# A change to a kernel

A Trainium2 kernel in raw Bass. Each change is traced through the code before it is run; then its result is given, and at the end why.

## The inputs

The reference program's inputs, by name, type and shape:

~~~text
x: float32 [8, 30, 30, 512]
L0_conv_w_q: float32 [512, 512]
L0_conv_b_q: float32 [512]
L0_conv_w_k: float32 [512, 512]
L0_conv_b_k: float32 [512]
L0_conv_w_v: float32 [512, 512]
L0_conv_b_v: float32 [512]
L0_conv_w_o: float32 [512, 512]
L0_conv_b_o: float32 [512]
L0_conv_dist_bias: float32 [60, 8]
L0_conv_dir_bias: float32 [16, 8]
L0_conv_ln1_g: float32 [512]
L0_conv_ln1_b: float32 [512]
L0_conv_w1: float32 [512, 2048]
L0_conv_b1: float32 [2048]
L0_conv_w2: float32 [2048, 512]
L0_conv_b2: float32 [512]
L0_conv_ln2_g: float32 [512]
L0_conv_ln2_b: float32 [512]
~~~

## The kernel

This version passes the check below. Parts that the changes do not touch are left out, as marked.

~~~python
from contextlib import ExitStack
import concourse.bass as bass
from concourse import mybir
F32 = mybir.dt.float32
F32R = mybir.dt.float32r
I32 = mybir.dt.int32
ALU = mybir.AluOpType
ACT = mybir.ActivationFunctionType
P = 128
IMAGES, GRID, D = 8, 30, 512
S = GRID * GRID
NH = 8
DK = D // NH
FF = 2048
KC = D // P
PAIRS = NH // 2
# ... lines 17 to 19 left out
ROWS = 4
TILE = ROWS * GRID
TILES = -(-GRID // ROWS)
LAST = S - (TILES - 1) * TILE
SPAD = TILES * TILE
HALF = S // 2
SHIFTS = GRID + ROWS * (TILES - 1) + 2
UROWS, UCOLS = SHIFTS + ROWS - 1, 2 * GRID - 1
WINDOW = SHIFTS * GRID
# ... lines 29 to 35 stand in the diff
        def sem(name):
            return ctx.enter_context(nc.semaphore(name))
        CH = 413
        NCH = UROWS * UCOLS // CH
        assert NCH * CH == UROWS * UCOLS
# ... lines 41 to 58 stand in the diff
            def _(sp):
# ... lines 60 to 89 stand in the diff
                    dve.wait_ge(u_ready, j + 1)
                    nc.vector.tensor_copy(u_sb[:, j * CH:(j + 1) * CH], u_ps[0:NH, j % 4, 0:CH]).then_inc(u_copied, 1)
                n = 0
                for i in range(2):
# ... lines 94 to 104 stand in the diff
                for j in range(NCH):
                    if j >= 4:
# ... lines 107 to 113 stand in the diff
        def ps(name):
# ... lines 115 to 155 stand in the diff
        turned = sem("turned")
# ... lines 157 to 181 stand in the diff
                for counted in from_one:
                    sp.sem_inc(counted, 1)
# ... lines 184 to 295 stand in the diff
                            if t == 0 and c is not None:
                                stage(b, 0, c)
                            if t == 0 and h:
# ... lines 299 to 321 stand in the diff
                    top = (SHIFTS - ROWS + 1 - ROWS * t) * GRID + GRID - 1
                    nc.vector.tensor_tensor_reduce(s1[0:TILE, :, 0:HALF], s1[0:TILE, :, 0:HALF], window(h, TILE, top),
                                                   1.0, -3e38, ALU.add, ALU.max, maxima[:, t:t + 1]).then_inc(maxed, 1)
                def spread_max(b, h):
                    dve.wait_ge(turned, b * NH + (h + 1))
                    a = s1[0:TILES, 0:1, 0:TILE].to_broadcast([TILES, TILES, TILE])
# ... lines 328 to 343 stand in the diff
                            first_max(b, 0, i)
# ... lines 345 to 353 stand in the diff
                                first_max(b, h + 1, before)
                            add_bias(b, h, t)
# ... lines 356 to 387 stand in the diff
                    mm.then_inc(v_ready, 1)
                    for i in between[1:]:
                        first_scores(b, 0, i)
                def first_scores(b, h, t):
# ... lines 392 to 398 stand in the diff
                        pe.wait_ge(maxed, b * STEPS + (TILES * h + t))
                    for n in range(2):
                        mm = nc.tensor.matmul(s1[0:TILE, n, 0:HALF], q_hi2[0:DK, s, t * TILE:(t + 1) * TILE],
                                              k_hilo[0:DK, s, n * HALF:(n + 1) * HALF], start=True, stop=True)
                    mm.then_inc(first_ready, 1)
                def turn_max(b, h):
                    pe.wait_ge(maxed, b * STEPS + TILES * (h + 1))
                    nc.tensor.matmul(s1[0:TILES, 0, 0:TILE], maxima[:, :], ident[:, :], start=True, stop=True)\
                      .then_inc(turned, 1)
                def scores(b, h, t):
                    s, m, i = h % 2, tile_rows(t), TILES * h + t
                    if t == 0:
                        pe.wait_ge(lo_split, b * NH + (h + 2))
                        pe.wait_ge(max_spread, b * NH + (h + 2))
# ... lines 413 to 419 stand in the diff
                                         start=True, stop=False)
                    for n in range(2):
                        q = slice(n * HALF, (n + 1) * HALF)
                        mm = nc.tensor.matmul(st[i % 2][0:m, n, 0:HALF], k_hi1[:, s, t * TILE:t * TILE + m], q_lom[:, s, q],
                                              start=False, stop=True)
# ... lines 425 to 444 stand in the diff
                        if t == TURN_V:
                            turn_max(b, 0)
# ... lines 447 to 453 stand in the diff
                                turn_max(b, h + 1)
                            if before is not N:
                                first_scores(b, h + 1, before)
# ... lines 457 to 462 left out
                            for u in range(2 if t == TILES - 1 else 1 if t and len(late) > PV_LAG else 0):
                                weigh_values(b, *late.pop(0), h + 1, between if not u else N)
                            if t == 1 and c is not None:
# ... lines 466 to 471 stand in the diff
TT = SUB * SUBS
NT = TOKENS // TT
NEWTON = 3
RSQRT_MAGIC = 0x5F3759DF
def feed_forward(nc, dram):
    with ExitStack() as ctx:
        def sb(name, shape, dt=F32):
            return ctx.enter_context(nc.sbuf_tensor(name, shape, dt))
        def ps(name, shape):
            return ctx.enter_context(nc.psum_tensor(name, shape, F32))
        def sem(name):
            return ctx.enter_context(nc.semaphore(name))
# ... lines 484 to 490 left out
        ident = sb("ident2", [SUB, SUB])
# ... lines 492 to 506 left out
        sums = sb("sums_sb", [P, NH * TOKENS // P])
# ... lines 508 to 523 left out
        x_landed = [sem("x_landed_even"), sem("x_landed_odd")]
# ... lines 525 to 559 left out
        with nc.Block() as block:
            @block.sync
            def _(sp):
                def load_context(t, c):
# ... lines 564 to 566 left out
                    sp.sem_inc(sp_passed, 1)
# ... lines 568 to 573 left out
                def load_x(t, u, e):
                    sp.wait_ge(out_stored[e], u * 16)
                    sp.dma_start(res[:, e], dram["x"][bass.ds(t * TT, TT), :].rearrange("(s p) n -> p s n", p=SUB))\
                      .then_inc(x_landed[e], 16)
                def load_weights(n):
                    name, to, begin, end = weights[n]
                    with sp.Fori(begin, end) as k:
                        sp.dma_start(to[1][:, bass.ds(k, 1)].rearrange("p a n -> p (a n)").bitcast(F32),
                                     dram[name][bass.ds(k * P, P), :]).then_inc(weights_landed[n], 16)
                def front(t, u, e):
                    sp.dma_start(sums[:, :], dram["sums"].rearrange("h (a n) -> (h a) n", a=P // NH)).then_inc(sums_landed, 16)
                    load_weights(0)
                    for row, name in ((bo_row, "b_o"), (g1_row, "ln1_g"), (be1_row, "ln1_b"), (g2_row, "ln2_g"),
                                      (be2_row, "ln2_b"), (b2_row, "b2")):
                        sp.dma_start(row[:, :], dram[name].to_broadcast([SUB, D])).then_inc(rows_landed, 16)
                    for col, name in ((b1_col, "b1"), (g1_col, "ln1_g_col"), (be1_col, "ln1_b_col")):
                        sp.dma_start(col[:, :], dram[name]).then_inc(rows_landed, 16)
# ... lines 591 to 619 left out
            def _(pool):
# ... lines 621 to 648 left out
                def first(t, u, e):
                    nc.gpsimd.memset(ident[:, :], 0.0).then_inc(ident_set, 1)
                    pool.wait_ge(ident_set, 1)
                    nc.gpsimd.affine_select(out=ident[:, :], in_=ident[:, :], compare_op=ALU.not_equal, fill=1.0,
                                            base=0, pattern=[[-1, SUB]], channel_multiplier=1).then_inc(ident_set, 1)
# ... lines 654 to 713 left out
            def _(dve):
# ... lines 715 to 748 left out
                def h_lower(t, f):
                    dve.wait_ge(h_hi, t * FC + (f + 1))
                    nc.vector.tensor_tensor(h_t[1][:, f % 2], g[:, f % 2], h_t[0][:, f % 2].bitcast(F32),
                                            ALU.subtract).then_inc(h_split, 1)
# ... lines 753 to 757 left out
                def weights_lower(n):
                    dve.wait_ge(weights_hi, n + 1)
                    _, to, begin, end = weights[n]
                    nc.vector.tensor_tensor(to[1][:, begin:end], to[1][:, begin:end].bitcast(F32),
                                            to[0][:, begin:end].bitcast(F32), ALU.subtract).then_inc(weights_lo, 1)
                def front(t, u, e):
                    dve.wait_ge(sums_landed, 16)
                    nc.vector.reciprocal(sums[:, :], sums[:, :]).then_inc(inverted, 1)
# ... lines 766 to 807 left out
            def _(pe):
                PASSES = ((0, 0), (0, 1), (1, 0))
                def project_out(t, e, s):
# ... lines 811 to 813 left out
                    for k in range(KC):
                        for x, w in PASSES:
                            mm = nc.tensor.matmul(z_ps[0:SUB, s, :], parts_t[e][x][:, k, s * SUB:(s + 1) * SUB], wo[w][:, k, :],
                                                  start=(k + x + w == 0), stop=(k == KC - 1 and x == 1))
                    mm.then_inc(z_ready, 1)
                def turn(t, e, c):
# ... lines 820 to 823 left out
                    for s in range(SUBS):
                        mm = nc.tensor.transpose(z_ps[:, c % SUBS, s * SUB:(s + 1) * SUB], res[:, e, s, c * P:(c + 1) * P],
                                                 ident[:, :])
                    mm.then_inc(turned, 1)
                def widen(t, e, f):
# ... lines 829 to 831 left out
                    for k in range(KC):
                        for x, w in ((0, 0), (1, 0), (0, 1)):
                            mm = nc.tensor.matmul(h_ps[:, f % 2, 0:TT], w1[w][:, k, f * P:(f + 1) * P], parts_t[e][x][:, k, :],
                                                  start=(k + x + w == 0), stop=(k == KC - 1 and w == 1))
                    mm.then_inc(h_ready, 1)
                def narrow(t, f, first_tile):
# ... lines 838 to 842 left out
                    for s in range(SUBS):
                        for x, w in PASSES:
                            mm = nc.tensor.matmul(y_ps[0:SUB, s, :], h_t[x][:, f % 2, s * SUB:(s + 1) * SUB], w2[w][:, f, :],
                                                  start=(f + x + w == 0), stop=(f == FC - 1 and x == 1))
                    mm.then_inc(y_step, 1)
# ... lines 848 to 854 left out
                def body(t, u, e, has_prev, has_next):
                    for f in range(FC):
# ... lines 857 to 863 left out
                        if OUT_AT <= f < OUT_AT + SUBS and has_next:
                            project_out(t + 1, 1 - e, f - OUT_AT)
                    narrow(t, FC - 1, not has_prev)
# ... lines 867 to 877 stand in the diff
    r, c = np.indices((UROWS, UCOLS))
    dh = (GRID + 1 - r).astype(np.float64)
    dw = (GRID - 1 - c).astype(np.float64)
# ... lines 881 to 887 left out
def kernel(**inputs):
# ... lines 889 to 904 left out
        arrays[name + "_col"] = columns(name)
    nc = bacc.Bacc("TRN2", target_bir_lowering=False, num_devices=1)
# ... lines 907 to 912 stand in the diff
    build(nc, dram)
    got = run_bass_kernel_spmd(nc, [arrays], core_ids=[0])
    return got.results[0]["out"].reshape(IMAGES, GRID, GRID, D)
~~~

## The check

Each version is built for the chip and then run in the instruction-level simulator with its race detector on. The run must end, and the outputs must be finite and agree with the reference within bounds. A version can fail by a data race, a semaphore race, a deadlock, NaN or inf, wrong values, a read of memory that it has not written, or a refusal by the build. The simulator fills memory that was never written with NaN and refuses most reads of bytes that still belong to an earlier tile.

## Change 1, to the kernel above

~~~diff
--- before.py
+++ after.py
@@ -29,7 +29,7 @@
 SCALE = DK ** -0.5
 def tile_rows(t):
     return TILE if t < TILES - 1 else LAST
-def prepare_tables(nc, dram, bias, wv_hi, wv_lo):
+def prepare(nc, dram, x_hi, x_lo, v_hi, k_hi1, q_hi2, ident, spread):
     with ExitStack() as ctx:
         def sb(name, shape, dt=F32):
             return ctx.enter_context(nc.sbuf_tensor(name, shape, dt))
@@ -41,18 +41,20 @@
         table = sb("table", [DISTS + DIRS, NH])
         onehot = sb("onehot", [DISTS + DIRS, UROWS * UCOLS])
         u_sb = sb("u_sb", [NH, UROWS * UCOLS])
-        raw = sb("raw", [P, 3, KC, D])
         qk_split = sb("qk_split", [P, PAIRS, 2, 2, KC, P], F32R)
+        wv_split = sb("wv_split", [P, 2, KC, D], F32R)
         u_ps = ctx.enter_context(nc.psum_tensor("u_ps", [P, 4, 512], F32))
         table_landed = sem("table_landed")
-        raw_landed = sem("raw_landed")
+        raw_landed = [sem("wq_landed"), sem("wk_landed"), sem("wv_landed")]
+        first_x_landed = sem("first_x_landed")
         u_ready = sem("u_ready")
         u_copied = sem("u_copied")
         skew_stored = sem("skew_stored")
-        bias_landed = sem("bias_landed")
+        x_hi_done = sem("first_x_hi")
         w_hi_done = sem("w_hi_done")
         w_lo_done = sem("w_lo_done")
-        qk_stored = sem("qk_stored")
+        split_stored = sem("split_stored")
+        constant_step = sem("constant_step")
         u_view = u_sb[:, :].rearrange("h (r c) -> h r c", c=UCOLS)
         with nc.Block() as block:
             @block.sync
@@ -60,30 +62,38 @@
                 sp.dma_start(table[0:DISTS, :], dram["dist_bias"]).then_inc(table_landed, 16)
                 sp.dma_start(table[DISTS:DISTS + DIRS, :], dram["dir_bias"]).then_inc(table_landed, 16)
                 sp.dma_start(onehot[:, :], dram["displacement_onehot"]).then_inc(table_landed, 16)
-                for i, name in enumerate(("w_q", "w_k", "w_v")):
-                    sp.dma_start(raw[:, i], dram[name].rearrange("(k p) n -> p k n", p=P)).then_inc(raw_landed, 16)
+                for i, name in enumerate(("w_q", "w_k")):
+                    for k in range(KC):
+                        sp.dma_start(qk_split[:, :, i, 1, k].bitcast(F32),
+                                     dram[name][k * P:(k + 1) * P, :].rearrange("p (c n) -> p c n", c=PAIRS))\
+                          .then_inc(raw_landed[i], 16)
+                sp.dma_start(wv_split[:, 1].bitcast(F32), dram["w_v"].rearrange("(k p) n -> p k n", p=P)).then_inc(raw_landed[2], 16)
+                with sp.Fori(0, KC) as k:
+                    sp.dma_start(x_lo[:, bass.ds(k, 1)].rearrange("p a n -> p (a n)").bitcast(F32),
+                                 dram["x_t"][bass.ds(k * P, P), 0:S]).then_inc(first_x_landed, 16)
                 sp.wait_ge(u_copied, NCH)
                 for w in range(GRID):
                     sp.dma_start(dram["skew"][:, w].rearrange("h (r c) -> h r c", c=GRID),
                                  u_view[:, :, GRID - 1 - w:2 * GRID - 1 - w]).then_inc(skew_stored, 16)
                 sp.wait_ge(skew_stored, 16 * GRID)
-                for a in range(ROWS):
-                    o = (ROWS - 1 - a) * GRID
-                    sp.dma_start(bias[a * GRID:(a + 1) * GRID, :, :],
-                                 dram["skew"][:, :, o:o + WINDOW].rearrange("h w n -> w h n")).then_inc(bias_landed, 16)
-                sp.wait_ge(bias_landed, 16 * ROWS)
             @block.scalar
             def _(act):
-                act.wait_ge(raw_landed, 48)
                 for i in range(2):
+                    act.wait_ge(raw_landed[i], 16 * KC)
                     for c in range(PAIRS):
-                        nc.scalar.activation(qk_split[:, c, i, 0], raw[:, i, :, c * P:(c + 1) * P],
+                        nc.scalar.activation(qk_split[:, c, i, 0], qk_split[:, c, i, 1].bitcast(F32),
                                              ACT.Copy).then_inc(w_hi_done, 1)
-                nc.scalar.activation(wv_hi[:, :, :], raw[:, 2], ACT.Copy).then_inc(w_hi_done, 1)
-                act.wait_ge(w_lo_done, 2 * PAIRS)
+                act.wait_ge(raw_landed[2], 16)
+                nc.scalar.activation(wv_split[:, 0], wv_split[:, 1].bitcast(F32), ACT.Copy).then_inc(w_hi_done, 1)
+                act.wait_ge(first_x_landed, 16 * KC)
+                for k in range(KC):
+                    nc.scalar.activation(x_hi[:, k], x_lo[:, k].bitcast(F32), ACT.Copy).then_inc(x_hi_done, 1)
+                act.wait_ge(w_lo_done, 2 * PAIRS + 1)
                 act.dma_start(dram["qk_weights"].rearrange("c p n -> p c n"),
-                              qk_split[:, :, :, :, :, :].rearrange("p c i s k n -> p c (i s k n)").bitcast(F32)).then_inc(qk_stored, 16)
-                act.wait_ge(qk_stored, 16)
+                              qk_split[:, :, :, :, :, :].rearrange("p c i s k n -> p c (i s k n)").bitcast(F32)).then_inc(split_stored, 16)
+                act.dma_start(dram["v_weights"], wv_split[:, :, :, :].rearrange("p s k n -> p (s k n)").bitcast(F32))\
+                   .then_inc(split_stored, 16)
+                act.wait_ge(split_stored, 32)
             @block.vector
             def _(dve):
                 for j in range(NCH):
@@ -94,11 +104,32 @@
                     for c in range(PAIRS):
                         n += 1
                         dve.wait_ge(w_hi_done, n)
-                        nc.vector.tensor_tensor(qk_split[:, c, i, 1], raw[:, i, :, c * P:(c + 1) * P],
+                        nc.vector.tensor_tensor(qk_split[:, c, i, 1], qk_split[:, c, i, 1].bitcast(F32),
                                                 qk_split[:, c, i, 0].bitcast(F32), ALU.subtract).then_inc(w_lo_done, 1)
                 dve.wait_ge(w_hi_done, n + 1)
-                nc.vector.tensor_tensor(wv_lo[:, :, :], raw[:, 2], wv_hi[:, :, :].bitcast(F32),
+                nc.vector.tensor_tensor(wv_split[:, 1], wv_split[:, 1].bitcast(F32), wv_split[:, 0].bitcast(F32),
                                         ALU.subtract).then_inc(w_lo_done, 1)
+                for k in range(KC):
+                    dve.wait_ge(x_hi_done, k + 1)
+                    nc.vector.tensor_tensor(x_lo[:, k], x_lo[:, k].bitcast(F32), x_hi[:, k].bitcast(F32), ALU.subtract)
+            @block.gpsimd
+            def _(pool):
+                nc.gpsimd.memset(ident[:, :], 0.0).then_inc(constant_step, 1)
+                nc.gpsimd.memset(spread[:, :, :], -1.0).then_inc(constant_step, 1)
+                pool.wait_ge(constant_step, 2)
+                nc.gpsimd.affine_select(out=ident[:, :], in_=ident[:, :], compare_op=ALU.not_equal, fill=1.0,
+                                        base=0, pattern=[[-1, TILE]], channel_multiplier=1).then_inc(constant_step, 1)
+                flat = spread[:, :, :].rearrange("p a n -> p (a n)")
+                nc.gpsimd.affine_select(out=flat, in_=flat, compare_op=ALU.is_ge, fill=0.0, base=0,
+                                        pattern=[[1, SPAD]], channel_multiplier=-TILE).then_inc(constant_step, 1)
+                pool.wait_ge(constant_step, 4)
+                nc.gpsimd.affine_select(out=flat, in_=flat, compare_op=ALU.is_ge, fill=0.0, base=TILE - 1,
+                                        pattern=[[-1, SPAD]], channel_multiplier=TILE)
+                for t in range(TILES):
+                    nc.gpsimd.memset(v_hi[:, t, :, DK:DK + 1].bitcast(F32), 1.0)
+                nc.gpsimd.memset(q_hi2[:, :, S:SPAD].bitcast(F32), 0.0).then_inc(constant_step, 1)
+                pool.wait_ge(constant_step, 5)
+                nc.gpsimd.memset(k_hi1[DK:DK + TILES, :, :].bitcast(F32), 1.0)
             @block.tensor
             def _(pe):
                 pe.wait_ge(table_landed, 48)
@@ -107,7 +138,7 @@
                         pe.wait_ge(u_copied, j - 3)
                     nc.tensor.matmul(u_ps[0:NH, j % 4, 0:CH], table[:, :], onehot[:, j * CH:(j + 1) * CH],
                                      start=True, stop=True).then_inc(u_ready, 1)
-def attention(nc, dram, bias, wv_hi, wv_lo, images):
+def attention(nc, dram, images, x_hi, x_lo, v_hi, k_hi1, q_hi2, ident, spread):
     with ExitStack() as ctx:
         def sb(name, shape, dt=F32):
             return ctx.enter_context(nc.sbuf_tensor(name, shape, dt))
@@ -115,41 +146,40 @@
             return ctx.enter_context(nc.psum_tensor(name, [P, 2, 512], F32))
         def sem(name):
             return ctx.enter_context(nc.semaphore(name))
-        x_raw = sb("x_raw", [P, 2, S])
-        x_hi = sb("x_hi", [P, KC, S], F32R)
-        x_lo = sb("x_lo", [P, KC, S], F32R)
+        bias = sb("bias", [TILE, NH, WINDOW])
         w_qk = sb("w_qk", [P, 2, 2, KC, P], F32R)
-        v = sb("v", [TILE, TILES, PAIRS, 3, DK])
+        v_lo = sb("v_lo", [TILE, TILES, D], F32R)
         probs = sb("probs", [TILE, 3, S])
-        q_f = sb("q_f", [P, 2, S])
-        k_f = sb("k_f", [P, 2, S])
-        q_hi2 = sb("q_hi2", [P, 2, SPAD], F32R)
+        p_parts = sb("p_parts", [P, 6, S], F32R)
+        wv = p_parts[:, :, :].rearrange("p a n -> p (a n)")[:, 0:2 * KC * D]
+        q_f = sb("q_f", [P, S])
+        k_f = sb("k_f", [P, S])
         k_hilo = sb("k_hilo", [P, 2, S], F32R)
-        k_hi1 = sb("k_hi1", [DK + TILES, 2, S], F32R)
         q_lom = sb("q_lom", [DK + TILES, 2, SPAD], F32R)
-        ctx_sb = sb("ctx_sb", [P, 2, S])
+        ctx_sb = sb("ctx_sb", [DK + 1, S])
         maxima = sb("maxima", [TILE, TILES])
         b_qk = sb("b_qk", [P, 2, PAIRS])
         bv = sb("bv", [TILE, D])
-        ident = sb("ident", [TILE, TILE])
-        spread = sb("spread", [TILES, TILES, TILE])
         st = [ps("st0"), ps("st1")]
         s1 = ps("s1")
         ct = ps("ct")
-        x_landed = [sem("x_landed0"), sem("x_landed1")]
+        x_landed = sem("x_landed")
+        x_upper_done = sem("x_upper_done")
         x_split = sem("x_split")
         wqk_landed = sem("wqk_landed")
+        wv_landed = sem("wv_landed")
         small_landed = sem("small_landed")
-        constants_set = sem("constants_set")
+        bias_landed = sem("bias_landed")
         qk_ready = sem("qk_ready")
         qk_staged = sem("qk_staged")
         head_hi = sem("head_hi")
         hi_copied = sem("hi_copied")
+        q_lo_done = sem("q_lo_done")
         lo_split = sem("lo_split")
-        pool_step = sem("pool_step")
-        pool_passed = sem("pool_passed")
         v_ready = sem("v_ready")
         v_staged = sem("v_staged")
+        v_upper_done = sem("v_upper_done")
+        v_split = sem("v_split")
         first_ready = sem("first_ready")
         first_seen = sem("first_seen")
         maxed = sem("maxed")
@@ -157,25 +187,46 @@
         max_spread = sem("max_spread")
         scores_ready = sem("scores_ready")
         biased = sem("biased")
+        p_upper_done = sem("p_upper_done")
         exped = sem("exped")
+        split_by_pool = sem("split_by_pool")
+        split_by_dve = sem("split_by_dve")
         pv_done = sem("pv_done")
         ctx_copied = sem("ctx_copied")
-        ctx_stored = [sem("ctx_stored0"), sem("ctx_stored1")]
+        ctx_stored = sem("ctx_stored")
         STEPS = NH * TILES
         N = None
-        FIRST = {True: [(N, N, N), (N, N, N), (N, 0, N), (1, N, N), (2, N, 3), (4, N, 5), (6, N, 7), (N, N, N)],
+        FIRST = {True: [(N, N, N), (N, N, N), (N, N, N), (N, 0, 1), (2, N, 3), (4, N, 5), (6, N, 7), (N, N, N)],
                  False: [(N, N, N), (N, 0, N), (1, N, N), (2, N, 3), (4, N, N), (5, N, 6), (7, N, N), (N, N, N)]}
         FIRST_V = [[], [], [0, 1], [2, 3], [4, 5], [6, 7], [], []]
         TURN_V = 6
         PV_LAG = 2
+        DVE_TILES = (1, 4)
+        QK_LOWER_AT = 3
         def halves(a):
             return a.rearrange("p (t n) -> p t n", t=2)
         def window(h, rows, top):
             stop = top - S
             return halves(bias[0:rows, h, top:(stop if stop >= 0 else None):-1])
-        def stages_pair(h):
-            return h // 2 + 1 if h % 2 == 0 and h // 2 + 1 < PAIRS else None
-        from_one = [x_split, qk_ready, v_ready, lo_split, max_spread, scores_ready, biased, pv_done, ctx_copied, *ctx_stored]
+        def pair_after(h):
+            return (h + 1) // 2 if h % 2 and h + 1 < NH else None
+        def wait_split(eng, b, s):
+            t = s % TILES
+            mine = [u for u in range(TILES) if (u in DVE_TILES) == (t in DVE_TILES)]
+            count = s // TILES * len(mine) + mine.index(t) + 1
+            eng.wait_ge(split_by_dve if t in DVE_TILES else split_by_pool, b * (NH * len(mine)) + (count + 1))
+        def lower_probs(eng, ops, b, h, t):
+            s, m = TILES * h + t, tile_rows(t)
+            eng.wait_ge(exped, b * STEPS + (s + 1))
+            eng.wait_ge(pv_done, b * STEPS + (s - 1 if s >= 3 else 1))
+            ops.tensor_tensor(p_parts[0:m, 3 + s % 3], probs[0:m, s % 3], p_parts[0:m, s % 3].bitcast(F32), ALU.subtract)\
+               .then_inc(split_by_dve if t in DVE_TILES else split_by_pool, 1)
+        def each_image(eng, image):
+            with eng.Fori(0, images - 1) as b:
+                image(b, True)
+            image(images - 1, False)
+        from_one = [x_split, qk_ready, v_ready, lo_split, max_spread, scores_ready, biased, pv_done, ctx_copied,
+                    ctx_stored, split_by_dve, split_by_pool]
         with nc.Block() as block:
             @block.sync
             def _(sp):
@@ -184,112 +235,123 @@
         with nc.Block() as block:
             @block.sync
             def _(sp):
+                def load_pair(c):
+                    sp.dma_start(w_qk[:, :, :, :, :].rearrange("p i s k n -> p (i s k n)").bitcast(F32),
+                                 dram["qk_weights"][c]).then_inc(wqk_landed, 16)
+                def load_v_weights():
+                    sp.dma_start(wv.bitcast(F32), dram["v_weights"]).then_inc(wv_landed, 16)
                 sp.dma_start(b_qk[:, 0], dram["b_q"]).then_inc(small_landed, 16)
                 sp.dma_start(b_qk[:, 1], dram["b_k"]).then_inc(small_landed, 16)
                 sp.dma_start(bv[:, :], dram["b_v"].to_broadcast([TILE, D])).then_inc(small_landed, 16)
-                with sp.Fori(0, images) as b:
-                    for k in range(KC):
-                        if k >= 2:
-                            sp.wait_ge(x_split, b * KC + (k - 1 + 1))
-                        else:
-                            sp.wait_ge(x_split, b * KC + 1)
-                        sp.dma_start(x_raw[:, k % 2, :], dram["x_t"][k * P:(k + 1) * P, bass.ds(b * S, S)])\
-                          .then_inc(x_landed[k % 2], 16)
-                    for c in range(PAIRS):
+                with sp.Fori(0, 1):
+                    load_pair(0)
+                    load_v_weights()
+                for a in range(ROWS):
+                    o = (ROWS - 1 - a) * GRID
+                    sp.dma_start(bias[a * GRID:(a + 1) * GRID, :, :],
+                                 dram["skew"][:, :, o:o + WINDOW].rearrange("h w n -> w h n")).then_inc(bias_landed, 16)
+                def image(b, has_next):
+                    for c in range(1, PAIRS):
                         sp.wait_ge(qk_ready, b * (2 * PAIRS) + (2 * c + 1))
-                        sp.dma_start(w_qk[:, :, :, :, :].rearrange("p i s k n -> p (i s k n)").bitcast(F32),
-                                     dram["qk_weights"][c]).then_inc(wqk_landed, 16)
+                        load_pair(c)
+                    if has_next:
+                        sp.wait_ge(v_ready, b * TILES + (TILES + 1))
+                        sp.wait_ge(qk_ready, b * (2 * PAIRS) + (2 * PAIRS + 1))
+                        load_pair(0)
+                        with sp.Fori(0, KC) as k:
+                            sp.dma_start(x_lo[:, bass.ds(k, 1)].rearrange("p a n -> p (a n)").bitcast(F32),
+                                         dram["x_t"][bass.ds(k * P, P), bass.ds(b * S + S, S)]).then_inc(x_landed, 16)
+                        sp.wait_ge(pv_done, b * STEPS + (STEPS + 1))
+                        load_v_weights()
+                each_image(sp, image)
             @block.gpsimd
             def _(pool):
-                nc.gpsimd.memset(ident[:, :], 0.0).then_inc(pool_step, 1)
-                nc.gpsimd.memset(spread[:, :, :], -1.0).then_inc(pool_step, 1)
-                pool.wait_ge(pool_step, 2)
-                nc.gpsimd.affine_select(out=ident[:, :], in_=ident[:, :], compare_op=ALU.not_equal, fill=1.0,
-                                        base=0, pattern=[[-1, TILE]], channel_multiplier=1).then_inc(pool_step, 1)
-                flat = spread[:, :, :].rearrange("p a n -> p (a n)")
-                nc.gpsimd.affine_select(out=flat, in_=flat, compare_op=ALU.is_ge, fill=0.0, base=0,
-                                        pattern=[[1, SPAD]], channel_multiplier=-TILE).then_inc(pool_step, 1)
-                pool.wait_ge(pool_step, 4)
-                nc.gpsimd.affine_select(out=flat, in_=flat, compare_op=ALU.is_ge, fill=0.0, base=TILE - 1,
-                                        pattern=[[-1, SPAD]], channel_multiplier=TILE).then_inc(pool_step, 1)
-                for t in range(TILES):
-                    nc.gpsimd.memset(v[:, t, :, 1, :], 1.0).then_inc(pool_step, 1)
-                pool.wait_ge(pool_step, 5 + TILES)
-                nc.gpsimd.memset(q_hi2[:, :, S:SPAD].bitcast(F32), 0.0).then_inc(pool_step, 1)
-                pool.wait_ge(pool_step, 6 + TILES)
-                nc.gpsimd.memset(k_hi1[DK:DK + TILES, :, :].bitcast(F32), 1.0).then_inc(pool_step, 1)
-                pool.wait_ge(pool_step, 7 + TILES)
-                nc.gpsimd.engine_nop().then_inc(constants_set, 1)
-                base = 7 + TILES
-                per = KC + NH
-                with pool.Fori(0, images) as b:
-                    pool.wait_ge(qk_ready, b * (2 * PAIRS) + 1)
-                    pool.wait_ge(v_ready, b * TILES + 1)
-                    for k in range(KC):
-                        pool.wait_ge(x_landed[k % 2], (b * (KC // 2) + (k // 2 + 1)) * 16)
-                        pool.sem_inc(pool_passed, 1)
-                        nc.gpsimd.tensor_copy(x_hi[:, k], x_raw[:, k % 2]).then_inc(pool_step, 1)
-                        pool.wait_ge(pool_step, b * per + (base + k + 1))
-                        nc.gpsimd.tensor_tensor(x_lo[:, k], x_raw[:, k % 2], x_hi[:, k].bitcast(F32),
-                                                ALU.subtract).then_inc(x_split, 1)
-                        pool.wait_ge(x_split, b * KC + (k + 2))
+                def lower_qk(b, h):
+                    s, r = h % 2, DK * (h % 2)
+                    pool.wait_ge(hi_copied, b * NH + (h + 1))
+                    nc.gpsimd.tensor_tensor(q_lom[0:DK, s, 0:S], q_f[r:r + DK], q_hi2[r:r + DK, s, 0:S].bitcast(F32),
+                                            ALU.subtract).then_inc(q_lo_done, 1)
+                    pool.wait_ge(q_lo_done, b * NH + (h + 1))
+                    nc.gpsimd.tensor_tensor(k_hilo[DK:P, s], k_f[r:r + DK], k_hilo[r:r + DK, s].bitcast(F32),
+                                            ALU.subtract).then_inc(lo_split, 1)
+                    pool.wait_ge(lo_split, b * NH + (h + 2))
+                def lower_x(b, k):
+                    pool.wait_ge(x_upper_done, b * KC + (k + 1))
+                    nc.gpsimd.tensor_tensor(x_lo[:, k], x_lo[:, k].bitcast(F32), x_hi[:, k].bitcast(F32),
+                                            ALU.subtract).then_inc(x_split, 1)
+                    pool.wait_ge(x_split, b * KC + (k + 2))
+                def image(b, has_next):
+                    lower_qk(b, 0)
                     for h in range(NH):
-                        s, j, r = h % 2, (h // 2) % 2, DK * (h % 2)
-                        pool.wait_ge(hi_copied, b * NH + (h + 1))
-                        nc.gpsimd.tensor_tensor(q_lom[0:DK, s, 0:S], q_f[r:r + DK, j], q_hi2[r:r + DK, s, 0:S].bitcast(F32),
-                                                ALU.subtract).then_inc(pool_step, 1)
-                        pool.wait_ge(pool_step, b * per + (base + KC + h + 1))
-                        nc.gpsimd.tensor_tensor(k_hilo[DK:P, s], k_f[r:r + DK, j], k_hilo[r:r + DK, s].bitcast(F32),
-                                                ALU.subtract).then_inc(lo_split, 1)
-                        pool.wait_ge(lo_split, b * NH + (h + 2))
+                        for t in range(TILES):
+                            if t not in DVE_TILES:
+                                lower_probs(pool, nc.gpsimd, b, h, t)
+                                wait_split(pool, b, TILES * h + t)
+                            if t == QK_LOWER_AT and h + 1 < NH:
+                                lower_qk(b, h + 1)
+                            if has_next and h == NH - 1 and t < KC:
+                                lower_x(b, t)
+                each_image(pool, image)
             @block.scalar
             def _(act):
                 def stage(b, i, c):
                     act.wait_ge(qk_ready, b * (2 * PAIRS) + (2 * c + i + 2))
-                    act.wait_ge(lo_split, b * NH + (1 + (2 * (c - 1) if c >= 2 else 0)))
-                    out = halves(q_f[:, c % 2, S - 1::-1]) if i == 0 else halves(k_f[:, c % 2, :])
-                    nc.scalar.activation(out, s1[:, :, 0:HALF], ACT.Identity, bias=b_qk[:, i, c:c + 1],
+                    act.wait_ge(lo_split, b * NH + (2 * c + 1))
+                    src = st[0] if c == 0 and i == 1 else s1
+                    out = halves(q_f[:, S - 1::-1]) if i == 0 else halves(k_f[:, :])
+                    nc.scalar.activation(out, src[:, :, 0:HALF], ACT.Identity, bias=b_qk[:, i, c:c + 1],
                                          scale=SCALE if i == 0 else 1.0).then_inc(qk_staged, 1)
                 def upper(b, h, part):
-                    s, j, r = h % 2, (h // 2) % 2, DK * (h % 2)
+                    s, r = h % 2, DK * (h % 2)
                     if part == 0:
                         act.wait_ge(qk_staged, b * (2 * PAIRS) + (2 * (h // 2) + 2))
                         act.wait_ge(scores_ready, b * STEPS + (1 + (TILES * (h - 1) if h else 0)))
-                        nc.scalar.activation(q_hi2[0:DK, s, 0:S], q_f[r:r + DK, j], ACT.Copy)
-                        nc.scalar.activation(k_hilo[0:DK, s], k_f[r:r + DK, j], ACT.Copy).then_inc(head_hi, 1)
+                        nc.scalar.activation(q_hi2[0:DK, s, 0:S], q_f[r:r + DK], ACT.Copy)
+                        nc.scalar.activation(k_hilo[0:DK, s], k_f[r:r + DK], ACT.Copy).then_inc(head_hi, 1)
                     else:
-                        nc.scalar.activation(q_hi2[DK:P, s, 0:S], q_f[r:r + DK, j], ACT.Copy)
+                        nc.scalar.activation(q_hi2[DK:P, s, 0:S], q_f[r:r + DK], ACT.Copy)
                         if r:
-                            nc.scalar.activation(k_hilo[DK:P, s], k_f[r:r + DK, j], ACT.Copy)
-                        nc.scalar.activation(k_hi1[0:DK, s], k_f[r:r + DK, j], ACT.Copy).then_inc(hi_copied, 1)
+                            nc.scalar.activation(k_hilo[DK:P, s], k_f[r:r + DK], ACT.Copy)
+                        nc.scalar.activation(k_hi1[0:DK, s], k_f[r:r + DK], ACT.Copy).then_inc(hi_copied, 1)
+                def upper_v(b, t):
+                    act.wait_ge(v_staged, b * TILES + (t + 1))
+                    m = tile_rows(t)
+                    nc.scalar.activation(v_hi[0:m, t, :, 0:DK], probs[0:m, t % 3, 0:D].rearrange("p (h n) -> p h n", n=DK),
+                                         ACT.Copy).then_inc(v_upper_done, 1)
+                def upper_x(b, k):
+                    act.wait_ge(x_landed, b * (KC * 16) + KC * 16)
+                    nc.scalar.activation(x_hi[:, k], x_lo[:, k].bitcast(F32), ACT.Copy).then_inc(x_upper_done, 1)
                 def exponentials(b, h, t):
-                    act.wait_ge(biased, b * STEPS + (TILES * h + t + 2))
-                    a = probs[0:tile_rows(t), (TILES * h + t) % 3, :]
+                    s, m = TILES * h + t, tile_rows(t)
+                    act.wait_ge(biased, b * STEPS + (s + 2))
+                    if s < 3:
+                        act.wait_ge(v_ready, b * TILES + (TILES + 1))
+                    else:
+                        act.wait_ge(pv_done, b * STEPS + (s - 1))
+                    a = probs[0:m, s % 3]
+                    nc.scalar.activation(p_parts[0:m, s % 3], a, ACT.Exp).then_inc(p_upper_done, 1)
                     nc.scalar.activation(a, a, ACT.Exp).then_inc(exped, 1)
                 def take_context(b, h):
                     act.wait_ge(pv_done, b * STEPS + (TILES * (h + 1) + 1))
-                    act.wait_ge(ctx_stored[h % 2], b * (PAIRS * 32) + (h // 2 * 32 + 1))
-                    nc.scalar.activation(halves(ctx_sb[:, h % 2, S - 1::-1]), ct[:, :, 0:HALF],
-                                         ACT.Copy).then_inc(ctx_copied, 1)
+                    act.wait_ge(ctx_stored, b * (NH * 32) + (h * 32 + 1))
+                    nc.scalar.activation(halves(ctx_sb[:, S - 1::-1]), ct[0:DK + 1, :, 0:HALF], ACT.Copy).then_inc(ctx_copied, 1)
                 def store_context(b, h):
-                    r = DK * (h % 2)
                     act.wait_ge(ctx_copied, b * NH + (h + 2))
-                    act.dma_start(dram["ctx"][h * DK:(h + 1) * DK, bass.ds(b * S, S)], ctx_sb[r:r + DK, h % 2, :])\
-                       .then_inc(ctx_stored[h % 2], 16)
-                    act.dma_start(dram["sums"][h:h + 1, bass.ds(b * S, S)], ctx_sb[DK - r:DK - r + 1, h % 2, :])\
-                       .then_inc(ctx_stored[h % 2], 16)
-                act.wait_ge(constants_set, 1)
+                    act.dma_start(dram["ctx"][h * DK:(h + 1) * DK, bass.ds(b * S, S)], ctx_sb[0:DK, :]).then_inc(ctx_stored, 16)
+                    act.dma_start(dram["sums"][h:h + 1, bass.ds(b * S, S)], ctx_sb[DK:DK + 1, :]).then_inc(ctx_stored, 16)
                 act.wait_ge(small_landed, 48)
                 nc.scalar.mul(b_qk[:, 0], b_qk[:, 0], SCALE).then_inc(small_landed, 1)
                 act.wait_ge(small_landed, 49)
-                with act.Fori(0, images) as b:
+                def image(b, has_next):
                     stage(b, 0, 0)
                     stage(b, 1, 0)
                     upper(b, 0, 0)
                     upper(b, 0, 1)
+                    for t in range(TILES):
+                        upper_v(b, t)
                     for h in range(NH):
-                        c = stages_pair(h)
-                        if h + 1 < NH:
+                        c = pair_after(h)
+                        if h + 1 < NH and c is None:
                             upper(b, h + 1, 0)
                         for t in range(TILES):
                             exponentials(b, h, t)
@@ -299,23 +361,32 @@
                                 take_context(b, h - 1)
                             if t == 1 and c is not None:
                                 stage(b, 1, c)
+                                upper(b, h + 1, 0)
                             if t == 1 and h:
                                 store_context(b, h - 1)
                             if t == 2 and h + 1 < NH:
                                 upper(b, h + 1, 1)
+                            if has_next and h == NH - 2 and 3 <= t < 3 + KC:
+                                upper_x(b, t - 3)
                     take_context(b, NH - 1)
                     store_context(b, NH - 1)
-                for stored in ctx_stored:
-                    act.wait_ge(stored, images * PAIRS * 32 + 1)
+                each_image(act, image)
+                act.wait_ge(ctx_stored, images * NH * 32 + 1)
             @block.vector
             def _(dve):
                 def take_v(b, t):
                     dve.wait_ge(v_ready, b * TILES + (t + 2))
+                    if t >= 3:
+                        dve.wait_ge(v_split, b * TILES + (t - 2))
                     m = tile_rows(t)
-                    src = st[t // 2 % 2][0:m, t % 2, :].rearrange("p (c e n) -> p c e n", e=2, n=DK)
-                    nc.vector.tensor_tensor(v[0:m, t, :, 0:3:2, :], src,
-                                            bv[0:m, :].rearrange("p (c e n) -> p c e n", e=2, n=DK),
+                    nc.vector.tensor_tensor(probs[0:m, t % 3, 0:D], st[(t // 2 + 1) % 2][0:m, t % 2, :], bv[0:m, :],
                                             ALU.add).then_inc(v_staged, 1)
+                def lower_v(b, t):
+                    dve.wait_ge(v_upper_done, b * TILES + (t + 1))
+                    m = tile_rows(t)
+                    nc.vector.tensor_tensor(v_lo[0:m, t].rearrange("p (h n) -> p h n", n=DK),
+                                            probs[0:m, t % 3, 0:D].rearrange("p (h n) -> p h n", n=DK),
+                                            v_hi[0:m, t, :, 0:DK].bitcast(F32), ALU.subtract).then_inc(v_split, 1)
                 def first_max(b, h, t):
                     dve.wait_ge(first_ready, b * STEPS + (TILES * h + t + 1))
                     dve.sem_inc(first_seen, 1)
@@ -328,16 +399,16 @@
                     nc.vector.tensor_tensor(q_lom[DK:DK + TILES, h % 2, :].rearrange("p (a n) -> p a n", a=TILES),
                                             a, spread[:, :, :], ALU.mult).then_inc(max_spread, 1)
                 def add_bias(b, h, t):
-                    s = TILES * h + t
+                    s, m = TILES * h + t, tile_rows(t)
                     dve.wait_ge(scores_ready, b * STEPS + (s + 2))
-                    dve.wait_ge(pv_done, b * STEPS + (1 + (s - 2 if s >= 3 else 0)))
-                    m = tile_rows(t)
+                    if s >= 3:
+                        wait_split(dve, b, s - 3)
                     top = ROWS * (TILES - 1 - t) * GRID + S - 1
                     nc.vector.tensor_tensor(halves(probs[0:m, s % 3, :]), st[s % 2][0:m, :, 0:HALF], window(h, m, top),
                                             ALU.add).then_inc(biased, 1)
-                dve.wait_ge(constants_set, 1)
                 dve.wait_ge(small_landed, 48)
-                with dve.Fori(0, images) as b:
+                dve.wait_ge(bias_landed, 16 * ROWS)
+                def image(b, has_next):
                     dve.wait_ge(pv_done, b * STEPS + 1)
                     for t in range(TILES):
                         for i in FIRST_V[t]:
@@ -345,9 +416,12 @@
                         if t == TURN_V:
                             spread_max(b, 0)
                         take_v(b, t)
+                        if t:
+                            lower_v(b, t - 1)
+                    lower_v(b, TILES - 1)
                     for h in range(NH):
                         for t in range(TILES):
-                            before, after, between = FIRST[stages_pair(h) is not None][t] if h + 1 < NH else (N, N, N)
+                            before, after, between = FIRST[pair_after(h) is not None][t] if h + 1 < NH else (N, N, N)
                             if t == TILES - 1 and h + 1 < NH:
                                 spread_max(b, h + 1)
                             if before is not N:
@@ -356,32 +430,44 @@
                             for i in (after, between):
                                 if i is not N:
                                     first_max(b, h + 1, i)
+                            if t - 1 in DVE_TILES:
+                                lower_probs(dve, nc.vector, b, h, t - 1)
+                each_image(dve, image)
             @block.tensor
             def _(pe):
                 def project(b, i, c):
+                    out = s1
                     if i == 0:
                         pe.wait_ge(wqk_landed, (b * PAIRS + (c + 1)) * 16)
-                        pe.wait_ge(max_spread, b * NH + (1 + (2 * c - 1 if c else 0)))
+                        pe.wait_ge(max_spread, b * NH + (2 * c + 1))
+                    elif c == 0:
+                        out = st[0]
+                        pe.wait_ge(biased, b * STEPS + 1)
                     else:
                         pe.wait_ge(qk_staged, b * (2 * PAIRS) + (2 * c + 1))
                     for k in range(KC):
                         for w, xs in ((0, x_hi), (0, x_lo), (1, x_hi)):
                             for n in range(2):
-                                mm = nc.tensor.matmul(s1[:, n, 0:HALF], w_qk[:, i, w, k, :],
+                                mm = nc.tensor.matmul(out[:, n, 0:HALF], w_qk[:, i, w, k, :],
                                                       xs[:, k, n * HALF:(n + 1) * HALF],
                                                       start=(k == 0 and w == 0 and xs is x_hi),
                                                       stop=(k == KC - 1 and w == 1))
                     mm.then_inc(qk_ready, 1)
                 def project_v(b, t, between):
                     m = tile_rows(t)
+                    if t == 0:
+                        pe.wait_ge(wv_landed, b * 16 + 16)
+                    if t == 2:
+                        pe.wait_ge(qk_staged, b * (2 * PAIRS) + 2)
                     if t < 4:
                         pe.wait_ge(biased, b * STEPS + 1)
                     else:
                         pe.wait_ge(v_staged, b * TILES + (t - 3))
                     for k in range(KC):
-                        for xs, w in ((x_hi, wv_hi), (x_hi, wv_lo), (x_lo, wv_hi)):
-                            mm = nc.tensor.matmul(st[t // 2 % 2][0:m, t % 2, :], xs[:, k, t * TILE:t * TILE + m], w[:, k, :],
-                                                  start=(k == 0 and xs is x_hi and w is wv_hi),
+                        for xs, w in ((x_hi, 0), (x_hi, 1), (x_lo, 0)):
+                            at = (w * KC + k) * D
+                            mm = nc.tensor.matmul(st[(t // 2 + 1) % 2][0:m, t % 2, :], xs[:, k, t * TILE:t * TILE + m], wv[:, at:at + D],
+                                                  start=(k == 0 and xs is x_hi and w == 0),
                                                   stop=(k == KC - 1 and xs is x_lo))
                         if k == KC // 2 - 1 and between:
                             first_scores(b, 0, between[0])
@@ -392,7 +478,7 @@
                     s = h % 2
                     if t == 0:
                         pe.wait_ge(head_hi, b * NH + (h + 1))
-                        pe.wait_ge(qk_staged, b * (2 * PAIRS) + 2 * min(PAIRS, (h + 1) // 2 + 1 if h else 1))
+                        pe.wait_ge(qk_staged, b * (2 * PAIRS) + 2 * (h // 2 + 1))
                         if h:
                             pe.wait_ge(max_spread, b * NH + (h + 1))
                     else:
@@ -413,7 +499,7 @@
                     if i < 2:
                         pe.wait_ge(v_staged, b * TILES + TILES)
                     else:
-                        pe.wait_ge(biased, b * STEPS + (i - 1 + 1))
+                        pe.wait_ge(biased, b * STEPS + i)
                     for n in range(2):
                         q = slice(n * HALF, (n + 1) * HALF)
                         nc.tensor.matmul(st[i % 2][0:m, n, 0:HALF], k_hilo[:, s, t * TILE:t * TILE + m], q_hi2[:, s, q],
@@ -425,20 +511,26 @@
                     mm.then_inc(scores_ready, 1)
                 def weigh_values(b, h, t, h_next=None, between=None):
                     m, i = tile_rows(t), TILES * h + t
-                    pe.wait_ge(exped, b * STEPS + (i + 1))
+                    pe.wait_ge(p_upper_done, b * STEPS + (i + 1))
                     if t == 0:
                         pe.wait_ge(ctx_copied, b * NH + (h + 1))
-                    e = h % 2
-                    vs = v[0:m, t, h // 2, e:e + 2, :].rearrange("p a n -> p (a n)")
+                        if h == 0:
+                            pe.wait_ge(v_split, b * TILES + TILES)
                     for n in range(2):
-                        mm = nc.tensor.matmul(ct[:, n, 0:HALF], vs, probs[0:m, i % 3, n * HALF:(n + 1) * HALF],
-                                              start=(t == 0), stop=(t == TILES - 1))
-                        if n == 0 and between is not N:
-                            first_scores(b, h_next, between)
+                        nc.tensor.matmul(ct[0:DK + 1, n, 0:HALF], v_hi[0:m, t, h], p_parts[0:m, i % 3, n * HALF:(n + 1) * HALF],
+                                         start=(t == 0), stop=False)
+                    for n in range(2):
+                        nc.tensor.matmul(ct[0:DK, n, 0:HALF], v_lo[0:m, t, h * DK:(h + 1) * DK],
+                                         p_parts[0:m, i % 3, n * HALF:(n + 1) * HALF], start=False, stop=False)
+                    if between is not N:
+                        first_scores(b, h_next, between)
+                    wait_split(pe, b, i)
+                    for n in range(2):
+                        mm = nc.tensor.matmul(ct[0:DK + 1, n, 0:HALF], v_hi[0:m, t, h], p_parts[0:m, 3 + i % 3, n * HALF:(n + 1) * HALF],
+                                              start=False, stop=(t == TILES - 1))
                     mm.then_inc(pv_done, 1)
-                pe.wait_ge(constants_set, 1)
-                with pe.Fori(0, images) as b:
-                    pe.wait_ge(x_split, b * KC + (KC + 1))
+                def image(b, has_next):
+                    pe.wait_ge(x_split, b * KC + 1)
                     project(b, 0, 0)
                     project(b, 1, 0)
                     for t in range(TILES):
@@ -447,7 +539,7 @@
                         project_v(b, t, FIRST_V[t])
                     late = []
                     for h in range(NH):
-                        c = stages_pair(h)
+                        c = pair_after(h)
                         for t in range(TILES):
                             before, after, between = FIRST[c is not None][t] if h + 1 < NH else (N, N, N)
                             if t == TILES - 1 and h + 1 < NH:
@@ -466,6 +558,7 @@
                                 project(b, 1, c)
                     for at in late:
                         weigh_values(b, *at)
+                each_image(pe, image)
 TOKENS = IMAGES * S
 SUB = 120
 SUBS = 3
@@ -867,11 +960,19 @@
                 tiles(pe, front, body, nothing)
 def build(nc, dram, images=IMAGES):
     with ExitStack() as ctx:
-        bias = ctx.enter_context(nc.sbuf_tensor("bias", [TILE, NH, WINDOW], F32))
-        wv_hi = ctx.enter_context(nc.sbuf_tensor("wv_hi", [P, KC, D], F32R))
-        wv_lo = ctx.enter_context(nc.sbuf_tensor("wv_lo", [P, KC, D], F32R))
-        prepare_tables(nc, dram, bias, wv_hi, wv_lo)
-        attention(nc, dram, bias, wv_hi, wv_lo, images)
+        def sb(name, shape, dt=F32):
+            return ctx.enter_context(nc.sbuf_tensor(name, shape, dt))
+        kept = {
+            "x_hi": sb("x_hi", [P, KC, S], F32R),
+            "x_lo": sb("x_lo", [P, KC, S], F32R),
+            "v_hi": sb("v_hi", [TILE, TILES, NH, DK + 1], F32R),
+            "k_hi1": sb("k_hi1", [DK + TILES, 2, S], F32R),
+            "q_hi2": sb("q_hi2", [P, 2, SPAD], F32R),
+            "ident": sb("ident", [TILE, TILE]),
+            "spread": sb("spread", [TILES, TILES, TILE]),
+        }
+        prepare(nc, dram, **kept)
+        attention(nc, dram, images, **kept)
     feed_forward(nc, dram)
 def displacement_onehot():
     import numpy as np
@@ -907,6 +1008,7 @@
     dram = {name: nc.dram_tensor(name, a.shape, mybir.dt.from_np(a.dtype), kind="ExternalInput").ap()
             for name, a in arrays.items()}
     for name, shape in (("skew", (NH, GRID, UROWS * GRID)), ("qk_weights", (PAIRS, P, 4 * KC * P)),
+                        ("v_weights", (P, 2 * KC * D)),
                         ("ctx", (D, TOKENS)), ("sums", (NH, TOKENS)), ("inverse", (NH, TOKENS))):
         dram[name] = nc.dram_tensor(name, shape, F32, kind="Internal").ap()
     dram["out"] = nc.dram_tensor("out", (TOKENS, D), F32, kind="ExternalOutput").ap()
~~~

### Trace

1. Hunks in order.
- `prepare`: splits w_q, w_k and w_v in place (`qk_split`, `wv_split`), loads and splits image 0's x, sets the constants on Pool and stores `v_weights`.
- `attention` buffers: `bias` moves here, `v` becomes `v_hi`/`v_lo`, and `p_parts` is added with `wv` aliasing it. `q_f`, `k_f` and `ctx_sb` become single.
- Helpers: `pair_after`, `wait_split`, `lower_probs`, `each_image`, a new FIRST table, a new `from_one`.
- SP: loads one image ahead. Pool: `lower_qk`, `lower_x`, low parts of probs.
- ACT: `stage`, `upper_v`, `upper_x`, two exponentials per tile, 65-row context.
- DVE: V through `probs`, `lower_v`, low parts for tiles 1 and 4.
- PE: `project(1,0)` into `st[0]`, V banks swapped, three passes in `weigh_values`.
- `build`: kept buffers; `kernel`: the DRAM `v_weights`.

2. Space. TILES=8, TILE=120, S=900, SPAD=960, WINDOW=1800. Kept: 14400+14400+16640+7200+7680+480+3840 = 64640 bytes. Attention: bias 57600, w_qk 8192, v_lo 16384, probs 10800, p_parts 21600, q_f 3600, k_f 3600, k_hilo 7200, q_lom 7680, ctx_sb 3600, maxima 32, b_qk 32, bv 2048 = 142368. Total 207008. The Trainium skill's SBUF page gives about 208 KiB usable, so about 5,800 bytes remain. PSUM has four two-bank tensors, eight banks. Both fit.

3. `prepare` weights. Each of w_q and w_k adds 4*16=64 on its own semaphore, and ACT waits `16 * KC`. ACT copies part 1 to part 0 (`w_hi_done` 1..8), then V (9). DVE waits n=1..8 and overwrites part 1 in place, then waits 9. ACT waits `w_lo_done` 9 before both stores and `split_stored` 32 after them. ACT has issued its x copies by then, and DVE's weight work does not depend on them, so there is no cycle.

4. `prepare` x. Does anything read x_lo half landed? ACT waits `first_x_landed` at the full 64. DVE waits `x_hi_done` k+1 before the in-place subtraction, which carries no increment. Its reader is in a later Block, as the old w_v low part was, whose ninth `w_lo_done` no printed line awaited. The crossing rests on the Block's end ordering the engines.

5. Constants. Two memsets give 2, two selects give 4, then `wait_ge(constant_step, 4)` precedes the second select on `flat`. The q_hi2 memset gives 5. v_hi column 64 is set for all 120 rows, and `upper_v` writes only `0:DK`. k_hi1 rows 64..71 and the q_hi2 tail are set; `upper` writes neither. Nothing is read unwritten.

6. `wv` covers floats 0..4095 of p_parts, so slots 0..3 and part of 4. Can exponentials overwrite weights still needed? For s<3, ACT waits `v_ready` b*8+9, all eight projections with the initial one. `lower_probs` for s<3 waits `exped`, which follows that wait. The next `load_v_weights` waits `pv_done` b*64+65, the last weighing. PE waits `wv_landed` b*16+16. At b=0, 1 and 7 that is 16, 32 and 128, matching one load each. Closed.

7. Probability rings. For s>=3, ACT waits pv_done s-1, meaning tile s-3 weighed (1+(s-2)). The low slot uses the same target. DVE's `add_bias` waits tile s-3's split before overwriting probs. Pool has six tiles per head and DVE two. For s=9, t=1: count=1*2+0+1=3, target 4, which is one initial plus three. For s=63, t=7: 7*6+5+1=48, target 49. The b strides 48 and 16 match. PE takes `p_upper_done` for the high part and `wait_split` before the low pass.

8. ACT reads `a` for the high part, then rewrites `a` with no wait between. Is that a race? It is a write after a read on one engine; the PSUM page says ScalarE queues are strict FIFO, and nothing reads `a` stale, since both instructions need the old value before the second's own write. `exped` is attached to the second. Similarly `add_bias` s=0 and 1 rewrite slots last read by DVE's own `lower_v(6)` and `lower_v(7)`. ACT's reads are covered by `v_upper_done`. The vector page's DRAIN warning concerns read after write. What remains is how strictly the detector treats write after read.

9. V staging. take_v(3) rewrites slot 0 after `v_split` 1, and take_v(7) after 5. Banks: t=0,1 st[1]; 2,3 st[0]; 4,5 st[1]; 6,7 st[0]. PE t=2 waits `qk_staged` b*8+2, so the k projection in st[0] has been read. t=4 waits v_staged 1 (same bank as tile 0), and t=6 waits 3. scores i<2 wait all eight. No bank is met by two engines.

10. Single q_f/k_f. `pair_after` gives pairs 1, 2, 3 at h=1, 3, 5. stage(c=1) waits `lo_split` b*8+3: heads 0 and 1 lowered. Head 1's lowering waits `hi_copied`, so ACT's own reads of q_f are finished too. s1: project(0,1) waits `max_spread` 3, heads 0 and 1 spread; first_scores for head 2 waits qk_staged 4. These agree.

11. Next x. SP waits v_ready 9 and qk_ready 9 (image 0), after PE's last reading of x_hi and x_lo. `upper_x` waits the whole 64 per image at h=6; pair 3 is projected at h=5, so it is reachable. Pool lowers at h=7, and PE waits x_split b*4+1. At b=0 the initial one serves. w_qk: loads land 16..64, then 80 for image 1, which PE expects as (4+1)*16.

12. Deadlock. At h=1: ACT exp(0), stage q, take_context(0), exp(1), stage k, upper(2,0). take_context needs tile 7 weighed, which by the `late` rule falls at t=1 (list 7,8,9). That weighing needs Pool's tile 7 low part, whose exponent ACT has finished. The k projection needs only the q stage. At t=3, `after` 0 and `between` 1 come up on DVE after add_bias(3). PE issues `between` before `wait_split`, so DVE's later `lower_probs` cannot be needed first. DVE lowers tile 1 at t=2 and PE weighs it at t=3. Tile 4: DVE t=5, PE t=6. Pool's lower_qk(h+1) at t=3 needs ACT's t=2. The left-out lines that place `scores` and append to `late` limit this slightly.

13. `weigh_values` groups. start is on the first high pass in each bank; v_lo adds on rows 0..63, and the last pass adds 65 rows. The PSUM page's zero region is per bank and quadrant, and s1's `between` matmuls use other banks. Row 64 sums both parts of p, the proper denominator. Is a 65-column F32R stationary legal? It is within 128, and starts are multiples of 4 bytes; the Trainium skill does not say more. Operand dtypes agree.

14. Context. take_context(h) waits ctx_stored b*256+32h+1, and the final wait 8*256+1 fits two stores per head. Rows 0..63 and 64 go to ctx and sums. DVE waits bias_landed 64 before any window.

15. No fault was found. The riskiest access is the weight alias in p_parts, closed by `act.wait_ge(v_ready, b * TILES + (TILES + 1))` and SP's pv_done wait. Residual doubt lies in the odd 65-column operand, the same-engine rewrites and the placement of the unseen PE lines. The forecast is a pass.

Verdict before the run: it passes the check (chance of passing: 77 in 100).

### Result

The version failed with a data race.

~~~text
RaceCondition: Single-core race (core 0)
WRITE(probs) without proper synchronization with prior op READ(probs) which is DVE instruction #54, but this WRITE is only synchronized with DVE instructions through #53.
Prior Instruction I-2246 : DVE TensorTensor wait:S[v_upper_done]>=R[DVE_tmp_2224] out=[dt.float32r@v_lo_set+3072:[[4096, 120], [1, 512]]] in=[dt.float32@probs_set:[[2700, 120], [1, 512]], dt.float32@v_hi_set+3120:[[4160, 120], [65, 8], [1, 64]]] op=AluOpType.subtract  update:S[v_split]++1
Current Instruction I-2250 : DVE TensorTensor wait:S[scores_ready]>=R[DVE_tmp_2169] out=[dt.float32@probs_set:[[2700, 120], [1, 900]]] in=[dt.float32@st0_set:[[1024, 120], [512, 2], [1, 450]], dt.float32@bias_set+1739:[[14400, 120], [-1, 900]]] op=AluOpType.add  update:S[biased]++1
~~~

## Trying a fix

Step 8 names this pair but clears it by engine order. I-2246 is DVE #54: `v_lo_set+3072` is 6*512, so it is `lower_v(b, 6)`, reading probs slot 0. I-2250 is `add_bias` for s=0, overwriting that slot. Its `scores_ready` wait reaches back, through PE's `v_staged` wait, only to `take_v(b, 7)`, #53. Moving V through `probs` created the reader, and the changed `if s >= 3:` leaves s=0..2 without a wait for it. For s=1 the reader is `lower_v(b, 7)`, so the repair must supply all eight `v_split` counts. ACT has the same slip: `exponentials` reads `a`, then rewrites it with no wait between. `p_upper_done` at s+1 counts exactly that read.

~~~diff
--- before.py
+++ after.py
@@ -331,4 +331,5 @@
                     a = probs[0:m, s % 3]
                     nc.scalar.activation(p_parts[0:m, s % 3], a, ACT.Exp).then_inc(p_upper_done, 1)
+                    act.wait_ge(p_upper_done, b * STEPS + (s + 1))
                     nc.scalar.activation(a, a, ACT.Exp).then_inc(exped, 1)
                 def take_context(b, h):
@@ -404,4 +405,6 @@
                     if s >= 3:
                         wait_split(dve, b, s - 3)
+                    else:
+                        dve.wait_ge(v_split, b * TILES + TILES)
                     top = ROWS * (TILES - 1 - t) * GRID + S - 1
                     nc.vector.tensor_tensor(halves(probs[0:m, s % 3, :]), st[s % 2][0:m, :, 0:HALF], window(h, m, top),
~~~

Every DVE read of V in `probs` is now counted before s=0..2 overwrite it, and ACT's first exponential completes before the in-place one. Both waits name increments already issued earlier on the same engine, so neither can deadlock. The targets grow by 8 and 64 per image, without an initial one, as both semaphores start at zero. No space is added. The run stopped before the first head's exponentials, so a fault in weighing, context or the next image's loads may still be hidden. Chance of passing: 80 in 100.

The patched version passed the check.

The run confirms that the DVE pair needed a completion wait in the check; it was not made on a chip. The `v_split` wait cures the fault, though the try's "leaves s=0..2 without a wait for it" is too wide: `scores_ready` already orders s=2 after `lower_v(b, 5)`, issued before #53. No message named the ACT pair called "the same slip"; its wait, never tested alone, is order that no run shows to be needed.

## Why change 1 failed

The detector's message decides it: on this pair a rewrite needs a counted completion of the earlier read, not queue order. Before the change V had its own buffer `v`, so the ring's first writes had no V reader.

On a chip, likely only the checker objects: the Trainium skill's PSUM page calls VectorE's queue strict FIFO, and `lower_v(7)` runs between the pair. Not run on a chip.

The trace in hindsight. Step 8 went wrong. It found the exact pair, then closed it with a FIFO argument; `v_upper_done`, which it also cites, covers only ACT's reads. Whether the detector accepts queue order was left as a remark, although the check includes that detector.

The printed code gave the clue: `take_v` has `if t >= 3: dve.wait_ge(v_split, b * TILES + (t - 2))`, a DVE wait for DVE's own reads before it rewrites the same ring. Following `v_split` onward shows no such wait before `add_bias` at s<3. Step 7 checked `add_bias` for s>=3 only.

Step 8's other doubt, ACT's two `Exp` instructions on `a`, is ordered in the patched version, but no run shows that the check needed it. The recounted sums of step 2 and the bank order of step 9 hold.

To carry over. When a change lends a ring buffer to an earlier phase, check that the ring's first writes, often exempt from its waits, are ordered after the last reads of that phase by a counted completion, awaited directly or through another engine's semaphore, and when reader and writer are both on DVE by such a wait or an explicit drain.
